# A change to a kernel

A Trainium2 kernel in Tile for eight cores. Each change is traced through the code before it is run; then its result is given, and at the end why.

## The inputs

From the reference program:

~~~python
kernel_name = 'mk_pixart_resid_d2_seqx_r8_27b010'
~~~

The reference program's inputs, by name, type and shape, before any split over the cores:

~~~text
x: bfloat16 [16, 128, 128]
ctx_1024: bfloat16 [16, 128, 128]
condB_tau: bfloat16 [16]
fside_BxS2_0: bfloat16 [16, 128]
L0_xcond_Wq: bfloat16 [128, 128]
L0_xcond_bq: bfloat16 [128]
L0_xcond_Wk: bfloat16 [128, 128]
L0_xcond_bk: bfloat16 [128]
L0_xcond_Wv: bfloat16 [128, 128]
L0_xcond_bv: bfloat16 [128]
L0_xcond_Wo: bfloat16 [128, 128]
L0_xcond_bo: bfloat16 [128]
L0_ffn_Wg: bfloat16 [128, 8]
L0_ffn_W1: bfloat16 [8, 128, 512]
L0_ffn_b1: bfloat16 [8, 512]
L0_ffn_W2: bfloat16 [8, 512, 128]
L0_ffn_b2: bfloat16 [8, 128]
L1_xcond_Wq: bfloat16 [128, 128]
L1_xcond_bq: bfloat16 [128]
L1_xcond_Wk: bfloat16 [128, 128]
L1_xcond_bk: bfloat16 [128]
L1_xcond_Wv: bfloat16 [128, 128]
L1_xcond_bv: bfloat16 [128]
L1_xcond_Wo: bfloat16 [128, 128]
L1_xcond_bo: bfloat16 [128]
L1_ffn_Wg: bfloat16 [128, 8]
L1_ffn_bg: bfloat16 [8]
L1_ffn_W1: bfloat16 [8, 128, 512]
L1_ffn_b1: bfloat16 [8, 512]
L1_ffn_W2: bfloat16 [8, 512, 128]
L1_ffn_b2: bfloat16 [8, 128]
~~~

## The kernel

This version passes the check below.

~~~python
import numpy as np
import ml_dtypes
import concourse.bass as bass
import concourse.tile as tile
from concourse import mybir
from concourse.replica_groups import get_cc_xor_peer_info
BF = mybir.dt.bfloat16
F32 = mybir.dt.float32
I32 = mybir.dt.int32
ACT = mybir.ActivationFunctionType
ALU = mybir.AluOpType
AX = mybir.AxisListType
B8 = ("core_a", "core_b", "hbm")
E = 8
POOL_RS = ("m10", "m11")
SQ8 = 1.0 / float(np.sqrt(8.0))
def input_shard_spec():
    return {
        "x": (B8, None, None),
        "ctx_1024": (B8, None, None),
        "condB_tau": (B8,),
        "fside_BxS2_0": (B8, None),
    }
SEQUENCE = [
    6, 7, 93, 94, 27, 28, 29, 30, 11, 56, 57, 58, 59, 12, 31, 32, 33, 0, 8, 13, 19, 14, 1, 20,
    15, 16, 3, 10, 34, 35, 36, 21, 22, 25, 60, 23, 26, 37, 9, 40, 61, 2, 24, 39, 38, 41, 42, 62,
    4, 5, 63, 64, 65, 66, 68, 43, 44, 45, 46, 47, 67, 17, 69, 70, 50, 51, 48, 72, 18, 53, 52, 73,
    54, 85, 74, 71, 75, 55, 96, 76, 97, 86, 79, 87, 80, 81, 98, 99, 82, 95, 83, 100, 101, 102, 84, 103,
    119, 148, 111, 149, 104, 92, 105, 106, 115, 77, 150, 151, 152, 88, 123, 49, 78, 89, 153, 116, 112, 144, 107, 154,
    155, 108, 109, 156, 113, 110, 124, 120, 132, 117, 158, 157, 159, 114, 133, 118, 163, 127, 121, 122, 90, 136, 128, 145,
    175, 129, 125, 91, 224, 225, 137, 160, 161, 162, 140, 141, 226, 130, 176, 126, 131, 134, 200, 164, 201, 192, 193, 138,
    135, 179, 139, 142, 206, 207, 143, 167, 146, 204, 205, 202, 147, 203, 171, 227, 180, 228, 168, 210, 181, 208, 209, 196,
    211, 165, 229, 166, 184, 230, 231, 169, 170, 188, 232, 233, 172, 173, 174, 234, 235, 236, 217, 177, 178, 185, 186, 189,
    182, 216, 183, 197, 237, 239, 190, 187, 191, 194, 195, 238, 198, 240, 243, 244, 199, 241, 256, 245, 242, 214, 246, 215,
    257, 258, 212, 259, 213, 247, 250, 219, 248, 260, 251, 252, 222, 249, 261, 263, 262, 264, 265, 253, 254, 255, 291, 292,
    267, 293, 294, 270, 266, 268, 272, 295, 296, 218, 297, 269, 273, 271, 298, 299, 274, 275, 276, 279, 220, 277, 278, 310,
    301, 318, 306, 280, 300, 302, 281, 282, 283, 285, 303, 286, 287, 314, 284, 304, 307, 343, 311, 308, 305, 315, 327, 312,
    335, 344, 288, 223, 345, 346, 319, 221, 322, 323, 336, 309, 316, 339, 289, 313, 347, 328, 340, 324, 317, 348, 349, 320,
    321, 325, 350, 351, 352, 358, 359, 353, 331, 354, 326, 355, 329, 330, 332, 370, 356, 357, 374, 362, 360, 361, 379, 363,
    366, 367, 375, 376, 333, 334, 364, 365, 337, 338, 371, 368, 341, 290, 395, 369, 342, 372, 373, 380, 383, 384, 377, 378,
    387, 388, 396, 381, 382, 391, 392, 385, 389, 386, 390, 397, 393, 394,
]
SECOND = {
    12, 14, 16, 33, 36, 85, 87, 92, 102, 116, 129, 154, 181, 205, 213, 265,
}
class Bank:
    def __init__(self, kind, shape, dt, name):
        self.kind, self.shape, self.dt, self.name = kind, shape, dt, name
        self.left, self.slot, self.end, self._t = 0, None, 0.0, None
    def __getitem__(self, i):
        return self._t[i]
class Op:
    def __init__(self, eng, dur, fn, deps, banks, bonus):
        self.eng, self.dur, self.fn, self.deps, self.banks, self.bonus = eng, dur, fn, deps, banks, bonus
        self.users, self.level, self.start, self.end, self.alts, self.rows, self.same = [], 0.0, None, None, [], 128, None
class Order:
    OUT = {"pe": 190.0, "act": 150.0, "dve": 140.0, "pool": 160.0, "dma": 0.0}
    SAME = {"pe": 0.0, "act": 130.0, "dve": 120.0, "pool": 60.0}
    def __init__(self, kinds, name="b"):
        self.name = name
        self.ops, self.last, self.readers, self.kinds = [], {}, {}, kinds
        self.n, self.given = 0, set()
        self.bonus = None
    def bank(self, kind, shape, dt=F32):
        self.n += 1
        return Bank(kind, shape, dt, f"{self.name}{kind}{self.n}")
    def ready(self, key, t):
        o = Op("dma", 0.0, None, [], [], 0.0)
        o.start = o.end = t
        self.last.setdefault(key, []).append(o)
    def op(self, eng, dur, fn, r=(), w=(), banks=(), alts=()):
        deps = []
        for k in list(r) + list(w):
            deps += self.last.get(k, [])
        for k in w:
            deps += self.readers.get(k, [])
        o = Op(eng, dur, fn, list(dict.fromkeys(deps)), list(banks), self.bonus)
        o.alts = list(alts)
        for d in o.deps:
            d.users.append(o)
        for k in r:
            assert k in self.last or k in self.given, k
            self.readers.setdefault(k, []).append(o)
        for k in w:
            self.last.setdefault(k, []).append(o)
            self.readers[k] = []
        for b in banks:
            b.left += 1
        self.ops.append(o)
        return o
    def order(self):
        seen, stack = set(), [(o, False) for o in self.ops]
        while stack:
            o, back = stack.pop()
            if back:
                o.lead = o.bonus if o.bonus is not None else max([u.lead for u in o.users], default=0.0)
                o.level = o.dur + max([u.level + (self.SAME[o.eng] if u.eng == o.eng else self.OUT[o.eng]) for u in o.users], default=0.0)
            elif id(o) not in seen:
                seen.add(id(o))
                stack.append((o, True))
                stack += [(u, False) for u in o.users if id(u) not in seen]
        for o in self.ops:
            o.level += o.lead
        free = {"pe": 0.0, "act": 1500.0, "dve": 800.0, "pool": 5500.0}
        slots = {k: [0.0] * n for k, n in self.kinds.items()}
        todo, done, rows = list(self.ops), [], 128
        while todo:
            cand = []
            for o in todo:
                if any(d.end is None for d in o.deps):
                    continue
                bank_t = 0.0
                for k in slots:
                    need = sum(b.slot is None and b.kind == k for b in o.banks)
                    if need:
                        bank_t = max(bank_t, (sorted(s for s in slots[k] if s is not None) + [1e18] * need)[need - 1])
                if bank_t >= 1e18:
                    continue
                pickd = None
                for eng, dur, fn in [(o.eng, o.dur, o.fn)] + o.alts:
                    t = max(free[eng], bank_t)
                    if eng == "pe" and o.rows != rows:
                        dur += 109.0
                    if eng == "pe" and t < 5000.0:
                        dur *= 1.7
                    for d in o.deps:
                        t = max(t, d.end + (self.SAME[eng] if d.eng == eng else self.OUT[d.eng]))
                    if pickd is None or t + dur < pickd[0] + pickd[2]:
                        pickd = (t, eng, dur, fn)
                cand.append((pickd, o))
            assert cand, "no instruction can be ordered"
            first = min(cand, key=lambda c: c[0][0])
            near = [c for c in cand if c[0][1] == first[0][1] and c[0][0] <= first[0][0] + 20.0]
            (t, eng, dur, fn), o = max(near, key=lambda c: c[1].level)
            for b in o.banks:
                if b.slot is None:
                    b.slot = min((s, i) for i, s in enumerate(slots[b.kind]) if s is not None)[1]
                    slots[b.kind][b.slot] = None
            rows = o.rows if eng == "pe" else rows
            o.eng, o.dur, o.fn, o.start, o.end = eng, dur, fn, t, t + dur
            free[eng] = o.end
            for b in o.banks:
                b.left -= 1
                b.end = max(b.end, o.end + self.OUT[eng])
                if b.left == 0:
                    slots[b.kind][b.slot] = b.end
            todo.remove(o)
            done.append(o)
        return done
    def placed(self, seq, second):
        free = {"pe": 0.0, "act": 1500.0, "dve": 800.0, "pool": 5500.0}
        slots, rows, done = {k: [0.0] * n for k, n in self.kinds.items()}, 128, []
        assert sorted(seq) == list(range(len(self.ops)))
        for i in seq:
            o = self.ops[i]
            if i in second:
                o.eng, o.dur, o.fn = o.alts[0]
            t = free[o.eng]
            for b in o.banks:
                if b.slot is None:
                    when, b.slot = min((s, i) for i, s in enumerate(slots[b.kind]) if s is not None)
                    slots[b.kind][b.slot] = None
                    t = max(t, when)
            if o.eng == "pe":
                o.dur += 109.0 * (o.rows != rows)
                rows = o.rows
            for d in o.deps:
                t = max(t, d.end + ((o.same or self.SAME[o.eng]) if d.eng == o.eng else self.OUT[d.eng]))
            if o.eng == "pe" and t < 5000.0:
                o.dur *= 1.7
            o.start, o.end = t, t + o.dur
            free[o.eng] = o.end
            for b in o.banks:
                b.left -= 1
                b.end = max(b.end, o.end + self.OUT[o.eng])
                if b.left == 0:
                    slots[b.kind][b.slot] = b.end
            done.append(o)
        return done
    def as_recorded(self):
        free = {k: list(range(n)) for k, n in self.kinds.items()}
        for o in self.ops:
            for b in o.banks:
                if b.slot is None:
                    b.slot = free[b.kind].pop(0)
                b.left -= 1
                if b.left == 0:
                    free[b.kind].append(b.slot)
        return self.ops
    def keep_busy(self, done, fn, start, share):
        res, end = [], start
        for o in done:
            if o.eng == "pe":
                stop = end + (o.start - 40.0 - end) * share
                while True:
                    dur = 107.0 if end < 5000.0 else 56.0
                    if end + dur > stop:
                        break
                    f = Op("pe", dur, fn, [], [], 0.0)
                    f.start, f.end = end, end + dur
                    res.append(f)
                    end += dur
                end = max(end, o.end)
            res.append(o)
        return res
def mmc(n):
    return max(25.0, 0.495 * n + 2.5)
def dps(n, ptr=0):
    return (62 + n) * 1.04 + 60 * ptr
def dsb(n, ptr=0):
    return (66 + n) * 1.04 + 60 * ptr
def aps(n, ptr=0):
    return (61 + n) * 0.833 + 93 * ptr
def asb(n, ptr=0):
    return (112 + n) * 0.833 + 93 * ptr
def kernel(tc, ins, outs):
    nc = tc.nc
    out = outs[0]
    pe, dve, act, pool, sp = nc.tensor, nc.vector, nc.scalar, nc.gpsimd, nc.sync
    tab = np.zeros((128, 132), np.float32)
    tab[:, 0:128] = np.eye(128)
    for p in range(128):
        tab[p, 128 + (p % 32) // 8] = 1.0
    tab_d = nc.inline_tensor(tab.astype(ml_dtypes.bfloat16), name="tab")
    KINDS = {"h": 4, "m": 3}
    BASE = {"h": 0, "m": 4, "fill": 7}
    S = Order(KINDS)
    with (
        tc.sbuf_pool(name="w", bufs=1) as wp,
        tc.psum_pool(name="ps", bufs=1) as ps,
        tc.tile_pool(name="dr", bufs=1, space=bass.MemoryType.DRAM) as dp,
        nc.allow_non_contiguous_dma(reason="small bias and per-key tables"),
    ):
        cnt = [0]
        kept, replay, scratch, mark = {}, {}, [], [False]
        def T(shape, dt=BF):
            key = (tuple(shape), dt)
            if key in replay and replay[key]:
                return replay[key].pop(0)
            cnt[0] += 1
            t = wp.tile(shape, dt, name=f"t{cnt[0]}")
            kept.setdefault(key, []).append(t)
            if mark[0]:
                scratch.append(t)
            return t
        KB = 1024
        hw_t, sw_t, q_t, hw_done = [190.0], [1500.0], [0.0], []
        def load(eng, key, out_, in_, nbytes):
            eng.dma_start(out=out_, in_=in_)
            x = max(7.0, nbytes / (330.0 if nbytes > 100 * KB else 180.0))
            if eng is pool:
                issue = sw_t[0]
                sw_t[0] += 520.0
            else:
                issue = hw_t[0]
                if len(hw_done) >= 8:
                    issue = max(issue, hw_done[-8])
                hw_t[0] = issue + 364.0
            st = max(issue + 1000.0, q_t[0])
            q_t[0] = st + x
            if eng is not pool:
                hw_done.append(st + x + 900.0)
            S.ready(key, st + x + 900.0)
        zero = T([128, 128])
        dve.memset(zero[:], 0.0)
        act.preload_act_table_set("natural_log_exp_and_others")
        x0, ctx, tabt = T([128, 2, 128]), T([128, 2, 128]), T([128, 132])
        ident = tabt[:, 0:128]
        WN = ("k", "q", "v", "o")
        wraw = [T([128, 4, 128]) for l in range(2)]
        tau, dlt, rows, dltb = T([128, 2]), T([128, 2]), T([128, 6, 128]), T([128, 2, 128])
        dve.memset(rows[:], 0.0)
        w1, wb, w2, wgr, wgb, b2 = {}, {}, {}, {}, {}, {}
        for l in range(2):
            w1[l], wb[l], w2[l] = T([128, E, 512]), T([128, E, 512]), T([128, E, 4, 128])
            wgr[l], wgb[l], b2[l] = T([128, E]), T([128, E]), T([128, 128])
            dve.memset(wgb[l][96:128], 0.0)
            dve.memset(wgr[l][96:128], 0.0)
            dve.memset(b2[l][:], 0.0)
        load(sp, "x0", x0[:], ins["x"].rearrange("b s d -> s b d"), 64 * KB)
        load(act, "ctx", ctx[:], ins["ctx_1024"].rearrange("b s d -> s b d"), 64 * KB)
        load(sp, "tab", tabt[:], tab_d[:], 33 * KB)
        load(act, "wr0k", wraw[0][:, 0, :], ins["L0_xcond_Wk"][:], 32 * KB)
        load(sp, "tau", tau[:], ins["condB_tau"][:].unsqueeze(0).to_broadcast([128, 2]), 4 * KB)
        load(act, "wr0q", wraw[0][:, 1, :], ins["L0_xcond_Wq"][:], 32 * KB)
        load(sp, "wr0v", wraw[0][:, 2, :], ins["L0_xcond_Wv"][:], 32 * KB)
        load(sp, "dlt", dlt[:], ins["fside_BxS2_0"].rearrange("b s -> s b"), 30 * KB)
        for i, n in enumerate(("bq", "bv", "bo")):
            load(pool, f"{n}0", rows[0:1, i, :], ins[f"L0_xcond_{n}"][:].unsqueeze(0), 256)
        load(sp, "wr0o", wraw[0][:, 3, :], ins["L0_xcond_Wo"][:], 32 * KB)
        for l in range(2):
            load(sp, f"b1{l}", w1[l][127:128], ins[f"L{l}_ffn_b1"][:].unsqueeze(0), 8 * KB)
            load(sp, f"wgr{l}", wgr[l][0:127, :], ins[f"L{l}_ffn_Wg"][0:127, :], 2 * KB)
            load(sp, f"wgb{l}", wgb[l][0:127, :], ins[f"L{l}_ffn_Wg"][127:128, :].to_broadcast([127, E]), 2 * KB)
            if l == 1:
                load(sp, "wgr1", wgr[1][127:128, :], ins["L1_ffn_bg"][:].unsqueeze(0), 16)
            if l == 1:
                load(sp, "dltb", dltb[:], ins["fside_BxS2_0"].rearrange("b s -> (b s)").unsqueeze(0).to_broadcast([128, 256]).rearrange("p (b s) -> p b s", b=2), 64 * KB)
            load(pool if l == 0 else sp, f"b2{l}", b2[l][0:E], ins[f"L{l}_ffn_b2"][:], 2 * KB)
            for up in (True, False):
                for h in range(2):
                    es = slice(4 * h, 4 * h + 4)
                    if up:
                        load(sp, f"w1{l}{h}", w1[l][0:127, es, :], ins[f"L{l}_ffn_W1"][es, 0:127].rearrange("e d f -> d e f"), 508 * KB)
                        load(sp, f"wb{l}{h}", wb[l][0:127, es, :], ins[f"L{l}_ffn_W1"][es, 127:128, :].rearrange("e d f -> d e f").to_broadcast([127, 4, 512]), 508 * KB)
                    else:
                        load(sp, f"w2{l}{h}", w2[l][:, es], ins[f"L{l}_ffn_W2"][es].rearrange("e (p c) d -> p e c d", c=4), 512 * KB)
            if l == 0:
                for i, n in enumerate(WN):
                    load(sp, f"wr1{n}", wraw[1][:, i, :], ins[f"L1_xcond_W{n}"][:], 32 * KB)
                for i, n in enumerate(("bq", "bv", "bo")):
                    load(sp, f"{n}1", rows[0:1, 3 + i, :], ins[f"L1_xcond_{n}"][:].unsqueeze(0), 256)
        ones = T([128, 128])
        epst = T([128, 1], F32)
        dve.memset(ones[:], 0.0)
        dve.memset(ones[0:1], 1.0)
        dve.memset(epst[:], 1e-5)
        half = T([128, 1], F32)
        dve.memset(half[:], -0.5)
        xnm, gbs = {}, {}
        for l in range(2):
            for t in range(2):
                xnm[l, t] = T([128, 128])
                dve.memset(xnm[l, t][:, 127:128], 1.0)
                gbs[l, t] = T([128, 128])
                pool.memset(gbs[l, t][:, E:128], 0.0)
        dltb_s, exact_bufs = None, None
        def evac(dst, src, n, half, **k):
            S.op("dve", dps(n // 2 if half else n), lambda: dve.tensor_copy(dst, src()), alts=[("act", aps(n), lambda: act.copy(dst, src()))], **k)
        exps = []
        def layernorm(tag, xk, xt, xn, w):
            st, mv, lv, rs, xnT = T([128, 6], F32), T([128, 2], F32), T([128, 1], F32), T([128, 1], F32), T([128, 128])
            S.op("dve", 202, lambda: dve.bn_stats(st[:], xt), r=xk, w=[tag + "st"])
            S.op("dve", 75, lambda: dve.bn_aggr(mv[:], st[:]), r=[tag + "st"], w=[tag + "mv"])
            if tag in POOL_RS:
                S.op("dve", 70, lambda: dve.tensor_scalar(lv[:], mv[:, 1:2], 1e-5, None, ALU.add), r=[tag + "mv"], w=[tag + "lv"])
                S.op("pool", 505, lambda: pool.tensor_tensor(rs[:], lv[:], half[:], ALU.pow), r=[tag + "lv"], w=[tag + "rs"])
            else:
                exps.append(S.op("act", 188, lambda: act.activation(lv[:], mv[:, 1:2], ACT.Ln, bias=epst[:]), r=[tag + "mv"], w=[tag + "lv"]))
                exps.append(S.op("act", 94, lambda: act.activation(rs[:], lv[:], ACT.Exp, scale=-0.5), r=[tag + "lv"], w=[tag + "rs"]))
            S.op("dve", 256, lambda: dve.tensor_scalar(xn[:, 0:w], xt[:, 0:w], mv[:, 0:1], rs[:], ALU.subtract, ALU.mult), r=xk + [tag + "rs"], w=[tag + "xn"])
            p = S.bank("m", [128, 128], BF)
            S.op("pe", mmc(128), lambda: pe.transpose(p[:], xn[:], ident), r=[tag + "xn", "tab"], w=[tag + "p"], banks=[p])
            evac(xnT[:], lambda: p[:], 128, 1, r=[tag + "p"], w=[tag + "xnT"], banks=[p])
            return tag + "xnT", xnT
        tau_s, mtau, ed = T([128, 2], F32), T([128, 2, 4], F32), T([128, 2], F32)
        S.op("dve", 70, lambda: dve.tensor_scalar(tau_s[:], tau[:], SQ8, None, ALU.mult), r=["tau"], w=["tau_s"])
        for b in range(2):
            S.op("dve", 131, lambda b=b: dve.tensor_scalar(mtau[:, b, :], tabt[:, 128:132], tau_s[:, b : b + 1], None, ALU.mult), r=["tau_s", "tab"], w=[f"mtau{b}"])
        exps.append(S.op("act", 95, lambda: act.activation(ed[:], dlt[:], ACT.Exp, scale=SQ8), r=["dlt"], w=["ed"]))
        NOK = 66
        off, okt, edlim = T([128, NOK], F32), T([128, NOK]), T([128, 2], F32)
        S.op("pool", 177, lambda: pool.tensor_scalar(edlim[:], ed[:], 1e-13, 1e13, ALU.max, ALU.min), r=["ed"], w=["edlim"])
        S.op("pool", 146, lambda: pool.tensor_tensor(off[:, 64:66], edlim[:], ed[:], ALU.subtract), r=["edlim", "ed"], w=["off"])
        ctxT = T([128, 256])
        p_ctx = S.bank("m", [128, 256], BF)
        for b in range(2):
            S.op("pe", mmc(128), lambda b=b: pe.transpose(p_ctx[:, 128 * b : 128 * b + 128], ctx[:, b, :], ident), r=["ctx", "tab"], w=["ctxp"], banks=[p_ctx])
        evac(ctxT[:], lambda: p_ctx[:], 256, 1, r=["ctxp"], w=["ctxT"], banks=[p_ctx])
        wT = [T([128, 4, 128]) for l in range(2)]
        kz = T([128, 2, 2, 4, 128])
        vA = T([128, 2, 2, 16, 9])
        for l in range(2):
            S.op("dve", 100, lambda l=l: dve.tensor_copy(vA[:, l, :, :, 8], ed[:].unsqueeze(2).to_broadcast([128, 2, 16])), r=["ed"], w=[f"va{l}o"])
        def attn_weights(l):
            S.bonus = None
            for i, n in enumerate(WN):
                p = S.bank("m", [128, 128], BF)
                S.op("pe", mmc(128), lambda p=p, i=i: pe.transpose(p[:], wraw[l][:, i, :], ident), r=[f"wr{l}{n}", "tab"], w=[f"wtp{l}{n}"], banks=[p])
                evac(wT[l][:, i, :], lambda p=p: p[:], 128, 1, r=[f"wtp{l}{n}"], w=[f"wt{l}{n}"], banks=[p])
        def keys_values(l, exact=False):
            for b in range(2):
                p = S.bank("m", [128, 128])
                if not exact:
                    S.op("pe", mmc(128), lambda p=p, b=b: pe.matmul(p[:], wT[l][:, 0, :], ctxT[:, 128 * b : 128 * b + 128], start=True, stop=True), r=[f"wt{l}k", "ctxT"], w=[f"kp{l}{b}"], banks=[p])
                    def by_act(p=p, b=b):
                        for j in range(4):
                            act.activation(kz[:, l, b, j, :], p[:], ACT.Copy, scale=mtau[:, b, j : j + 1])
                    S.op("dve", 602, lambda p=p, b=b: dve.tensor_tensor(kz[:, l, b], p[:].unsqueeze(1).to_broadcast([128, 4, 128]), mtau[:, b, :].unsqueeze(2).to_broadcast([128, 4, 128]), ALU.mult), r=[f"kp{l}{b}", f"mtau{b}"], w=[f"kz{l}{b}"], banks=[p], alts=[("act", 4 * aps(128, 1), by_act)])
                pv = S.bank("m", [128, 128])
                def vmm(pv=pv, b=b):
                    pe.matmul(pv[:], ones[:], rows[:, 3 * l + 1, :], start=True, stop=False)
                    pe.matmul(pv[:], ctxT[:, 128 * b : 128 * b + 128], wT[l][:, 2, :], start=False, stop=True)
                S.op("pe", 2 * mmc(128), vmm, r=[f"wt{l}v", "ctxT", f"bv{l}"], w=[f"vp{l}{b}"], banks=[pv])
                if exact:
                    S.op("act", 251, lambda pv=pv, b=b: act.copy(vA[:, l, b, :, 0:8], pv[:].rearrange("k (h e) -> k h e", e=8)), r=[f"vp{l}{b}"], w=[f"va{l}{b}"], banks=[pv])
                    continue
                S.op("act", 251, lambda pv=pv, b=b: act.activation(vA[:, l, b, :, 0:8], pv[:].rearrange("k (h e) -> k h e", e=8), ACT.Copy, scale=ed[:, b : b + 1]), r=[f"vp{l}{b}", "ed"], w=[f"va{l}{b}"], banks=[pv])
        LEAD = 2500.0
        def attention(l, b, xk, xin, xout, xok, exact=False):
            tag, mark[0] = f"a{l}{b}", True
            S.bonus = LEAD * (1 - b)
            xn = T([128, 128])
            nk, xnT = layernorm(tag, xk, xin, xn, 128)
            q = S.bank("m", [128, 128])
            S.op("pe", mmc(128), lambda: pe.matmul(q[:], rows[:, 3 * l, :], ones[:], start=True, stop=False), r=[f"bq{l}"], w=[tag + "q0"], banks=[q])
            S.op("pe", mmc(128), lambda: pe.matmul(q[:], wT[l][:, 1, :], xnT[:], start=False, stop=True), r=[f"wt{l}q", nk, tag + "q0"], w=[tag + "q"], banks=[q])
            qT, pT = T([128, 128]), T([128, 4, 4, 128])
            evac(qT[:], lambda: q[:], 128, 0, r=[tag + "q"], w=[tag + "qT"], banks=[q])
            scs = [S.bank("h", [128, 4, 128]) for g in range(4)]
            o = S.bank("m", [128, 16, 9])
            def score(gs):
                for j in range(4):
                    for g in gs:
                        r = slice(32 * g, 32 * g + 32)
                        kk = kz[r, l, b, j, :]
                        pe.matmul(scs[g][:, j, :], qT[r, :] if exact else kk, kk if exact else qT[r, :], start=True, stop=True, skip_group_check=True)
            for gs in ((0, 1), (2, 3)):
                S.op("pe", 4 * mmc(128), lambda gs=gs: score(gs), r=[tag + "qT", f"kz{l}{b}"], w=[f"{tag}s{g}" for g in gs], banks=[scs[g] for g in gs]).rows = 32
            for g in range(4):
                if exact:
                    raw, cen, mx, ex = exact_bufs[g % 2]
                    S.op("dve", 600, lambda g=g, raw=raw: dve.tensor_tensor(raw[:], scs[g][:], dltb_s[:, b : b + 1, :].to_broadcast([128, 4, 128]), ALU.add), r=[f"{tag}s{g}", "dltb_s"], w=[f"{tag}raw{g}"], banks=[scs[g]])
                    S.op("dve", 600, lambda raw=raw, mx=mx: dve.reduce_max(mx[:], raw[:], axis=AX.X), r=[f"{tag}raw{g}"], w=[f"{tag}mx{g}"])
                    S.op("dve", 600, lambda raw=raw, cen=cen, mx=mx: dve.tensor_tensor(cen[:], raw[:], mx[:].unsqueeze(2).to_broadcast([128, 4, 128]), ALU.subtract), r=[f"{tag}raw{g}", f"{tag}mx{g}"], w=[f"{tag}cen{g}"])
                    exps.append(S.op("act", 478, lambda cen=cen, ex=ex: act.activation(ex[:], cen[:], ACT.Exp), r=[f"{tag}cen{g}"], w=[f"{tag}ex{g}"]))
                    tp = S.bank("m", [128, 4, 128], BF)
                    def flip(tp=tp, ex=ex):
                        for j in range(4):
                            pe.transpose(tp[:, j, :], ex[:, j, :], ident)
                    S.op("pe", 4 * 66, flip, r=[f"{tag}ex{g}"], w=[f"{tag}tp{g}"], banks=[tp])
                    S.op("act", 478, lambda g=g, tp=tp: act.copy(pT[:, g], tp[:]), r=[f"{tag}tp{g}"], w=[f"{tag}p{g}"], banks=[tp])
                else:
                    exps.append(S.op("act", 478, lambda g=g: act.activation(pT[:, g], scs[g][:], ACT.Exp), r=[f"{tag}s{g}"], w=[f"{tag}p{g}"], banks=[scs[g]]))
            for g in range(4):
                def pv(g=g):
                    for j in range(4):
                        h = 4 * g + j
                        pe.matmul(o[:, h, :], pT[:, g, j, :], vA[:, l, b, h, :], start=True, stop=True, skip_group_check=True)
                S.op("pe", 4 * 26, pv, r=[f"{tag}p{g}", f"va{l}{b}", f"va{l}o"], w=[tag + "o"], banks=[o])
            rd, ao, aoT = T([128, 16, 1], F32), T([128, 16, 8]), T([128, 128])
            S.op("dve", 165, lambda: dve.reciprocal(rd[:], o[:, :, 8:9]), r=[tag + "o"], w=[tag + "rd"], banks=[o])
            if not exact:
                lim, at = T([128, 16], F32), 16 * (2 * l + b)
                S.op("pool", 212, lambda: pool.tensor_scalar(lim[:], rd[:, :, 0], 1e-30, 1e15, ALU.max, ALU.min), r=[tag + "rd"], w=[tag + "lim"])
                S.op("pool", 176, lambda: pool.tensor_tensor(off[:, at : at + 16], lim[:], rd[:, :, 0], ALU.subtract), r=[tag + "lim", tag + "rd"], w=["off"])
            S.op("dve", 202, lambda: dve.tensor_tensor(ao[:], o[:, :, 0:8], rd[:].to_broadcast([128, 16, 8]), ALU.mult), r=[tag + "o", tag + "rd"], w=[tag + "ao"], banks=[o])
            p = S.bank("m", [128, 128], BF)
            S.op("pe", mmc(128), lambda: pe.transpose(p[:], ao[:].rearrange("q h e -> q (h e)"), ident), r=[tag + "ao"], w=[tag + "aop"], banks=[p])
            evac(aoT[:], lambda: p[:], 128, 1, r=[tag + "aop"], w=[tag + "aoT"], banks=[p])
            r = S.bank("m", [128, 128])
            S.op("pe", mmc(128), lambda: pe.matmul(r[:], ones[:], rows[:, 3 * l + 2, :], start=True, stop=False), r=[f"bo{l}", tag + "ao"], w=[tag + "r0"], banks=[r])
            S.op("pe", mmc(128), lambda: pe.matmul(r[:], aoT[:], wT[l][:, 3, :], start=False, stop=True), r=[tag + "aoT", f"wt{l}o", tag + "r0"], w=[tag + "r"], banks=[r])
            S.op("dve", 202, lambda: dve.tensor_tensor(xout, r[:], xin, ALU.add), r=[tag + "r"] + xk, w=[xok], banks=[r])
            mark[0] = False
        wg = {}
        def expert_weights(l):
            S.bonus = None
            for e in range(E):
                def sub(eng, e=e):
                    eng.tensor_tensor(w1[l][0:127, e], w1[l][0:127, e], wb[l][0:127, e], ALU.subtract)
                S.op("pool", 1105, lambda f=sub: f(pool), r=[f"w1{l}{e // 4}", f"wb{l}{e // 4}"], w=[f"we{l}{e}"], alts=[("dve", dsb(256), lambda f=sub: f(dve))] if l == 0 else [])
            wgf = T([128, E], F32)
            wg[l] = T([128, 2, E])
            S.op("pool", 155, lambda: pool.tensor_tensor(wgf[:], wgr[l][:], wgb[l][:], ALU.subtract), r=[f"wgr{l}", f"wgb{l}"], w=[f"wgf{l}"])
            S.op("pool", 130, lambda: pool.tensor_copy(wg[l][:, 0, :], wgf[:]), r=[f"wgf{l}"], w=[f"wgh{l}"])
            S.op("pool", 155, lambda: pool.tensor_tensor(wg[l][:, 1, :], wgf[:], wg[l][:, 0, :], ALU.subtract), r=[f"wgf{l}", f"wgh{l}"], w=[f"wg{l}"])
        def moe(l, t, xk, xin, xout, xok):
            tag, mark[0] = f"m{l}{t}", True
            S.bonus = LEAD * (1 - t)
            nk, xnT = layernorm(tag, xk, xin, xnm[l, t], 127)
            lg = S.bank("m", [128, E])
            def router():
                pe.matmul(lg[:], xnT[:], wg[l][:, 0, :], start=True, stop=False)
                pe.matmul(lg[:], xnT[:], wg[l][:, 1, :], start=False, stop=True)
            S.op("pe", 50, router, r=[nk, f"wg{l}"], w=[tag + "lg"], banks=[lg])
            top, sm, z, u, g0, gat = T([128, 8], F32), T([128, 1], F32), T([128, E], F32), T([128, E], F32), T([128, E], F32), T([128, E], F32)
            gb, gT = gbs[l, t], T([128, 128])
            S.op("dve", 73, lambda: dve.max(top[:], lg[:]), r=[tag + "lg"], w=[tag + "top"], banks=[lg])
            S.op("dve", 69, lambda: dve.tensor_tensor(sm[:], top[:, 0:1], top[:, 1:2], ALU.add), r=[tag + "top"], w=[tag + "sm"])
            S.op("dve", 133, lambda: dve.tensor_scalar(z[:], lg[:], top[:, 1:2], None, ALU.max), r=[tag + "top", tag + "lg"], w=[tag + "z"], banks=[lg])
            if l == 0:
                exps.append(S.op("act", 193, lambda: act.activation(u[:], z[:], ACT.Exp, scale=-2.0, bias=sm[:]), r=[tag + "z", tag + "sm"], w=[tag + "u"]))
                u1 = T([128, E], F32)
                S.op("dve", 73, lambda: dve.tensor_scalar(u1[:], u[:], 1.0, 1e30, ALU.add, ALU.min), r=[tag + "u"], w=[tag + "u1"])
                S.op("dve", 119, lambda: dve.reciprocal(g0[:], u1[:]), r=[tag + "u1"], w=[tag + "g0"])
            else:
                sm2 = T([128, 1], F32)
                S.op("dve", 69, lambda: dve.tensor_scalar(sm2[:], sm[:], -0.5, None, ALU.mult), r=[tag + "sm"], w=[tag + "sm2"])
                S.op("act", 193, lambda: act.activation(u[:], z[:], ACT.Tanh, bias=sm2[:]), r=[tag + "z", tag + "sm2", "gelu"], w=[tag + "u"])
                S.op("dve", 73, lambda: dve.tensor_scalar(g0[:], u[:], 0.5, 0.5, ALU.mult, ALU.add), r=[tag + "u"], w=[tag + "g0"])
            S.op("dve", 138, lambda: dve.scalar_tensor_tensor(gat[:], lg[:], top[:, 1:2], g0[:], ALU.is_ge, ALU.mult), r=[tag + "lg", tag + "top", tag + "g0"], w=[tag + "gat"], banks=[lg])
            w1v = w1[l][:].rearrange("d e (p c) -> d e c p", c=4)
            prev = [xk, xin]
            for e in range(E):
                h = S.bank("h", [128, 4, 128])
                hT = T([128, 4, 128])
                he, ye = f"{tag}h{e}", f"{tag}y{e}"
                def up(h=h, e=e):
                    for c in range(4):
                        pe.matmul(h[:, c, :], w1v[:, e, c, :], xnT[:], start=True, stop=True, skip_group_check=True)
                S.op("pe", 4 * mmc(128), up, r=[nk, f"we{l}{e}", f"b1{l}"], w=[he], banks=[h])
                if l == 1:
                    S.op("act", 478, lambda h=h, hT=hT: act.activation(hT[:], h[:], ACT.Gelu), r=[he, "gelu"], w=[he + "T"], banks=[h])
                else:
                    S.op("act", 478, lambda h=h, hT=hT: act.activation(hT[:], h[:], ACT.Relu), r=[he], w=[he + "T"], banks=[h], alts=[("dve", 598, lambda h=h, hT=hT: dve.tensor_scalar(hT[:], h[:], 0.0, None, ALU.max))])
                y = S.bank("m", [128, 128])
                def down(y=y, hT=hT, e=e):
                    for c in range(4):
                        pe.matmul(y[:], hT[:, c, :], w2[l][:, e, c, :], start=(c == 0), stop=(c == 3), skip_group_check=True)
                S.op("pe", 4 * mmc(128), down, r=[he + "T", f"w2{l}{e // 4}"], w=[ye], banks=[y])
                last = e == E - 1
                acc = None if last else T([128, 128], F32)
                dst = xout if last else acc[:]
                S.op("dve", 263, lambda dst=dst, y=y, e=e, pv=prev[1]: dve.scalar_tensor_tensor(dst, y[:], gat[:, e : e + 1], pv, ALU.mult, ALU.add), r=prev[0] + [ye, tag + "gat"], w=[xok if last else ye + "a"], banks=[y]).same = 200.0
                prev = [[ye + "a"], dst]
                if e == 3:
                    S.op("dve", 73, lambda: dve.tensor_copy(gb[:, 0:E], gat[:]), r=[tag + "gat"], w=[tag + "gb"])
                    gp = S.bank("m", [128, 128], BF)
                    S.op("pe", mmc(128), lambda: pe.transpose(gp[:], gb[:], ident), r=[tag + "gb"], w=[tag + "gp"], banks=[gp])
                    evac(gT[:], lambda: gp[:], 128, 1, r=[tag + "gp"], w=[tag + "gT"], banks=[gp])
                    bp = S.bank("m", [128, 128])
                    S.op("pe", mmc(128), lambda: pe.matmul(bp[:], gT[:], b2[l][:], start=True, stop=True), r=[tag + "gT", f"b2{l}"], w=[tag + "bp"], banks=[bp])
                    nx = T([128, 128], F32)
                    S.op("dve", 202, lambda nx=nx, pv=prev[1]: dve.tensor_tensor(nx[:], bp[:], pv, ALU.add), r=prev[0] + [tag + "bp"], w=[tag + "nx"], banks=[bp])
                    prev = [[tag + "nx"], nx[:]]
            mark[0] = False
        x1, x2, x3 = [[T([128, 128], F32) for t in range(2)] for i in (1, 2, 3)]
        x4 = [T([128, 128]) for t in range(2)]
        onesc, cnts, bad = T([128, 128]), T([128, 1], F32), T([128, 1], I32)
        bads, worst = T([128, 8, 1], I32), T([128, 1], I32)
        again = T([128, 8, 128])
        dve.memset(onesc[:], 1.0)
        flag = []
        def network(exact):
            del exps[:]
            if not exact:
                attn_weights(0)
            keys_values(0, exact)
            for t in range(2):
                attention(0, t, ["x0"], x0[:, t, :], x1[t][:], f"x1{t}", exact)
            if not exact:
                expert_weights(0)
            for t in range(2):
                moe(0, t, [f"x1{t}"], x1[t][:], x2[t][:], f"x2{t}")
            if not exact:
                attn_weights(1)
            keys_values(1, exact)
            if not exact:
                expert_weights(1)
            for t in range(2):
                attention(1, t, [f"x2{t}"], x2[t][:], x3[t][:], f"x3{t}", exact)
            S.ready("gelu", 0.0)
            S.bonus = None
            pre = S.op("act", 1283, lambda: act.preload_act_table_set("gelu_and_others"), w=["gelu"])
            if not exact:
                S.bonus = 1e5
                p = S.bank("m", [128, NOK])
                S.op("dve", 130, lambda: dve.tensor_scalar(okt[:], off[:], 0.0, None, ALU.is_equal), r=["off"], w=["okt"])
                S.op("pe", 50, lambda: pe.matmul(p[:], onesc[:], okt[:], start=True, stop=True), r=["okt"], w=["okp"], banks=[p])
                S.op("dve", 130, lambda: dve.reduce_sum(cnts[:], p[:], axis=AX.X), r=["okp"], w=["cnts"], banks=[p])
                S.op("dve", 70, lambda: dve.tensor_scalar(bad[:], cnts[:], -1.0, float(128 * NOK), ALU.mult, ALU.add), r=["cnts"], w=["bad"])
                S.op("pool", 1000, lambda: cc.remote_dma_broadcast_einops(bads[:], bad[:], remote_sem=cc.sems[2], repeat="R p f -> S p R f"), r=["bad"], w=["sent"])
                S.bonus = None
            for t in range(2):
                moe(1, t, [f"x3{t}"], x3[t][:], x4[t][:], f"x4{t}")
            if not exact:
                S.bonus = 1e6
                S.op("pool", 2500, lambda: cc.wait_inc(cc.sems[2], 16, acquire=[bads[:]]), r=["sent", "m11rs"], w=["bads"])
                S.op("dve", 430, lambda: dve.reduce_max(worst[:], bads[:, :, 0], axis=AX.X), r=["bads"], w=["worst"])
                S.op("pe", 300, lambda: flag.append(nc.values_load(worst[0:1], min_val=0, max_val=128 * NOK)), r=["worst"], w=["flag"])
                S.bonus = None
            for o_ in exps:
                pre.deps.append(o_)
                o_.users.append(pre)
        def emit(order):
            for o_ in order:
                for b in o_.banks:
                    if b._t is None:
                        b._t = ps.tile(b.shape, b.dt, name=b.name, offset=2048 * (BASE[b.kind] + b.slot))
                o_.fn()
        network(False)
        every = [dp.tile([8, 128, 128], BF, name=f"every{t}", addr_space="Local") for t in range(2)]
        ahead = dp.tile([8, 128, 1], I32, name="ahead", addr_space="Local")
        for t in range(2):
            sp.dma_start(out=every[t][:].rearrange("b s d -> (b s d)").rearrange("(p c) -> p c", p=128), in_=w2[1][:, 0:2].rearrange("p e c d -> p (e c d)"))
        fill_t = ps.tile([128, 512], F32, name="fill", offset=2048 * BASE["fill"])
        def fill():
            pe.matmul(fill_t[:, 0:128], zero[:], zero[:], start=True, stop=True)
        def fallback():
            nonlocal S, dltb_s, exact_bufs
            with tc.If(flag[0] > 0):
                S = Order(KINDS, "f")
                S.given = {"x0", "tab", "ctxT", "dltb", *(f"{k}{l}" for l in range(2) for k in ("bq", "bv", "bo", "wg", "b1", "b2")), *(f"wt{l}{n}" for l in range(2) for n in WN), *(f"we{l}{e}" for l in range(2) for e in range(E)), *(f"w2{l}{h}" for l in range(2) for h in range(2)), *(f"kz{l}{b}" for l in range(2) for b in range(2))}
                for key, ts in kept.items():
                    replay[key] = [t_ for t_ in ts if t_ in scratch]
                dltb_s = T([128, 2, 128], F32)
                exact_bufs = [(T([128, 4, 128], F32), T([128, 4, 128], F32), T([128, 4], F32), T([128, 4, 128])) for i in range(2)]
                S.op("dve", 300, lambda: dve.tensor_scalar(dltb_s[:], dltb[:], SQ8, None, ALU.mult), r=["dltb"], w=["dltb_s"])
                for l in range(2):
                    S.op("dve", 100, lambda l=l: dve.memset(vA[:, l, :, :, 8], 1.0), w=[f"va{l}o"])
                act.preload_act_table_set("natural_log_exp_and_others")
                network(True)
                emit(S.as_recorded())
                cc.remote_dma_broadcast_einops(again[:], x4[0][:], remote_sem=cc.sems[3], repeat="R p f -> S p R f")
                cc.wait_inc(cc.sems[3], 16, acquire=[again[:]])
                sp.dma_start(out=out.rearrange("(r t) s d -> t s r d", t=2)[0], in_=again[:])
        def exchange(cc, t, sem, first):
            for arm in tc.SwitchCoreId([mybir.EngineType.Pool]):
                rank = arm.logical % 8
                route = [get_cc_xor_peer_info(arm.logical - rank + r, r, node_id_4=arm.node_id_4) for r in range(8)]
                if rank:
                    to = route[rank]
                    if not first:
                        cc.remote_dma(ahead[rank], bad[:], remote_sem=sem, pid=to.peer_pid, routing_id=to.peer_routing_id, dma_engine_mask=to.peer_dma_mask)
                    cc.remote_dma(every[t][rank], x4[t][:], remote_sem=sem, pid=to.peer_pid, routing_id=to.peer_routing_id, dma_engine_mask=to.peer_dma_mask)
                else:
                    if first:
                        cc.wait_entry_barrier(synchronizes=[every[0][:], every[1][:]])
                    arrivals = sum(bin(route[r].peer_dma_mask).count("1") for r in range(1, 8))
                    cc.wait_inc(sem, arrivals if first else 2 * arrivals, acquire=[every[t][:]] if first else [every[t][:], ahead[:]])
            rows_of = out.rearrange("(r t) s d -> t r s d", t=2)[t]
            act.dma_start(out=rows_of[0], in_=x4[t][:])
            sp.dma_start(out=rows_of[1:8], in_=every[t][1:8])
        order = S.keep_busy(S.placed(SEQUENCE, SECOND), fill, 500.0, 1.0)
        first_send = next(i for i, o_ in enumerate(order) if o_ in S.last["sent"])
        with tc.manual_schedule():
            emit(order[:first_send])
        with tc.collective(replica_groups=[list(range(8))], shared_outs=[every[0][:], every[1][:], ahead[:], bads[:], again[:]], sems=4) as cc:
            with tc.manual_schedule():
                emit(order[first_send:])
            exchange(cc, 0, cc.sems[0], True)
            fallback()
            exchange(cc, 1, cc.sems[1], False)
~~~

## The check

Each version is built for the chip and then run in the instruction-level simulator with its race detector on. The run must end, and the outputs must be finite and agree with the reference within bounds. A version can fail by a data race, a semaphore race, a deadlock, NaN or inf, wrong values, a read of memory that it has not written, or a refusal by the build. The simulator fills memory that was never written with NaN and refuses most reads of bytes that still belong to an earlier tile. Tile gives a tile its slot at its first write; tiles of one tag take their slots in the order in which the code first writes them, while other ready work may be reordered; a deadlock over slots is found when the kernel is built. The race detector takes semaphore waits and drains, with what follows from them, as order. Queue order serves between TensorE's matmuls and transposes, except in the row-tile case below; on another engine it does not order a compute instruction's write after an earlier compute instruction's read, whatever the distance. It also counts as data races, when nothing orders them, two engines on one PSUM bank and 32-partition quadrant, reads included; two matmuls from different row tiles of one tiling mode into one bank and quadrant; and two Pool instructions in which different Q7 cores both read or both write the same 16 partitions, the cores being counted from each operand's start partition. A wait on an engine's compute instruction covers its earlier compute instructions. Most reads of SBUF or PSUM bytes last written under another tensor's name are refused, padding included.

## Change 1, to the kernel above

~~~diff
--- before.py
+++ after.py
@@ -22,26 +22,26 @@
         "fside_BxS2_0": (B8, None),
     }
 SEQUENCE = [
-    6, 7, 93, 94, 27, 28, 29, 30, 11, 56, 57, 58, 59, 12, 31, 32, 33, 0, 8, 13, 19, 14, 1, 20,
-    15, 16, 3, 10, 34, 35, 36, 21, 22, 25, 60, 23, 26, 37, 9, 40, 61, 2, 24, 39, 38, 41, 42, 62,
-    4, 5, 63, 64, 65, 66, 68, 43, 44, 45, 46, 47, 67, 17, 69, 70, 50, 51, 48, 72, 18, 53, 52, 73,
-    54, 85, 74, 71, 75, 55, 96, 76, 97, 86, 79, 87, 80, 81, 98, 99, 82, 95, 83, 100, 101, 102, 84, 103,
-    119, 148, 111, 149, 104, 92, 105, 106, 115, 77, 150, 151, 152, 88, 123, 49, 78, 89, 153, 116, 112, 144, 107, 154,
-    155, 108, 109, 156, 113, 110, 124, 120, 132, 117, 158, 157, 159, 114, 133, 118, 163, 127, 121, 122, 90, 136, 128, 145,
-    175, 129, 125, 91, 224, 225, 137, 160, 161, 162, 140, 141, 226, 130, 176, 126, 131, 134, 200, 164, 201, 192, 193, 138,
-    135, 179, 139, 142, 206, 207, 143, 167, 146, 204, 205, 202, 147, 203, 171, 227, 180, 228, 168, 210, 181, 208, 209, 196,
-    211, 165, 229, 166, 184, 230, 231, 169, 170, 188, 232, 233, 172, 173, 174, 234, 235, 236, 217, 177, 178, 185, 186, 189,
-    182, 216, 183, 197, 237, 239, 190, 187, 191, 194, 195, 238, 198, 240, 243, 244, 199, 241, 256, 245, 242, 214, 246, 215,
-    257, 258, 212, 259, 213, 247, 250, 219, 248, 260, 251, 252, 222, 249, 261, 263, 262, 264, 265, 253, 254, 255, 291, 292,
-    267, 293, 294, 270, 266, 268, 272, 295, 296, 218, 297, 269, 273, 271, 298, 299, 274, 275, 276, 279, 220, 277, 278, 310,
-    301, 318, 306, 280, 300, 302, 281, 282, 283, 285, 303, 286, 287, 314, 284, 304, 307, 343, 311, 308, 305, 315, 327, 312,
-    335, 344, 288, 223, 345, 346, 319, 221, 322, 323, 336, 309, 316, 339, 289, 313, 347, 328, 340, 324, 317, 348, 349, 320,
-    321, 325, 350, 351, 352, 358, 359, 353, 331, 354, 326, 355, 329, 330, 332, 370, 356, 357, 374, 362, 360, 361, 379, 363,
-    366, 367, 375, 376, 333, 334, 364, 365, 337, 338, 371, 368, 341, 290, 395, 369, 342, 372, 373, 380, 383, 384, 377, 378,
-    387, 388, 396, 381, 382, 391, 392, 385, 389, 386, 390, 397, 393, 394,
+    27, 28, 6, 7, 56, 57, 29, 30, 58, 8, 11, 59, 31, 0, 1, 2, 12, 13, 32, 14, 33, 19, 60, 20,
+    15, 34, 3, 9, 10, 16, 35, 36, 25, 26, 61, 62, 21, 22, 93, 94, 95, 37, 39, 63, 64, 23, 40, 17,
+    38, 41, 43, 44, 42, 65, 24, 66, 68, 45, 46, 47, 18, 50, 69, 67, 72, 4, 51, 52, 53, 70, 54, 55,
+    71, 96, 73, 5, 74, 75, 76, 97, 98, 79, 48, 99, 88, 82, 80, 81, 83, 87, 77, 100, 86, 85, 101, 102,
+    84, 148, 111, 112, 103, 104, 149, 106, 105, 150, 151, 115, 123, 90, 136, 152, 107, 108, 109, 110, 119, 153, 124, 113,
+    154, 89, 132, 116, 127, 114, 155, 156, 157, 158, 120, 117, 133, 49, 118, 163, 78, 128, 159, 137, 121, 91, 167, 92,
+    125, 129, 130, 122, 140, 224, 225, 226, 160, 134, 126, 164, 161, 141, 131, 144, 145, 162, 138, 202, 135, 139, 203, 142,
+    168, 143, 171, 172, 165, 166, 146, 147, 204, 205, 200, 175, 179, 169, 188, 201, 227, 208, 184, 180, 228, 170, 176, 229,
+    218, 230, 209, 181, 231, 173, 174, 177, 185, 210, 211, 196, 232, 192, 182, 234, 233, 178, 235, 236, 186, 183, 187, 189,
+    190, 191, 237, 193, 194, 197, 239, 240, 198, 238, 241, 214, 216, 195, 199, 256, 257, 243, 244, 242, 245, 206, 207, 246,
+    212, 258, 247, 259, 260, 261, 250, 215, 263, 251, 248, 213, 262, 264, 253, 252, 254, 265, 266, 219, 268, 269, 217, 267,
+    270, 255, 291, 292, 293, 294, 221, 272, 295, 296, 297, 273, 274, 271, 275, 276, 298, 306, 318, 279, 299, 300, 220, 280,
+    281, 302, 285, 307, 301, 277, 331, 282, 283, 284, 343, 303, 304, 310, 311, 314, 308, 344, 345, 305, 322, 312, 222, 327,
+    323, 315, 316, 319, 324, 328, 335, 336, 309, 346, 347, 348, 249, 278, 313, 286, 320, 349, 317, 325, 287, 358, 288, 289,
+    332, 359, 350, 351, 321, 352, 353, 354, 355, 362, 363, 326, 356, 357, 223, 339, 329, 330, 366, 367, 340, 374, 360, 370,
+    361, 333, 371, 334, 379, 375, 376, 364, 365, 337, 338, 368, 369, 341, 342, 290, 395, 372, 383, 377, 387, 380, 381, 373,
+    378, 391, 384, 385, 388, 389, 396, 397, 392, 393, 382, 386, 390, 394,
 ]
 SECOND = {
-    12, 14, 16, 33, 36, 85, 87, 92, 102, 116, 129, 154, 181, 205, 213, 265,
+    12, 14, 16, 33, 36, 81, 85, 87, 90, 181, 201, 205, 213, 265, 324,
 }
 class Bank:
     def __init__(self, kind, shape, dt, name):
@@ -187,19 +187,32 @@
                 if b.left == 0:
                     free[b.kind].append(b.slot)
         return self.ops
-    def keep_busy(self, done, fn, start, share):
+    def keep_busy(self, done, fn, start):
+        held = {}
+        for o in done:
+            for b in o.banks:
+                at = held.setdefault((b.kind, b.slot), [])
+                if not at or at[-1][2] is not b:
+                    if all(x[2] is not b for x in at):
+                        at.append((o.start, b.end, b))
         res, end = [], start
-        for o in done:
+        for o in sorted(done, key=lambda o: o.start):
             if o.eng == "pe":
-                stop = end + (o.start - 40.0 - end) * share
-                while True:
-                    dur = 107.0 if end < 5000.0 else 56.0
-                    if end + dur > stop:
-                        break
-                    f = Op("pe", dur, fn, [], [], 0.0)
-                    f.start, f.end = end, end + dur
-                    res.append(f)
-                    end += dur
+                stop, dur = o.start - 40.0, 107.0 if end < 5000.0 else 66.0
+                n = int((stop - end) / dur)
+                if n > 0:
+                    free = []
+                    for kind, num in self.kinds.items():
+                        for slot in range(num):
+                            at = held.get((kind, slot), [])
+                            before = max([e for t, e, b in at if t < o.start and b not in o.banks], default=0.0)
+                            if before <= max(end - 200.0, 0.0):
+                                free.append((before, kind, slot))
+                    if free:
+                        before, kind, slot = min(free)
+                        f = Op("pe", n * dur, lambda kind=kind, slot=slot, n=n: fn(kind, slot, n), [], [], 0.0)
+                        f.start, f.end = end, end + n * dur
+                        res.append(f)
                 end = max(end, o.end)
             res.append(o)
         return res
@@ -222,8 +235,8 @@
     for p in range(128):
         tab[p, 128 + (p % 32) // 8] = 1.0
     tab_d = nc.inline_tensor(tab.astype(ml_dtypes.bfloat16), name="tab")
-    KINDS = {"h": 4, "m": 3}
-    BASE = {"h": 0, "m": 4, "fill": 7}
+    KINDS = {"h": 4, "m": 4}
+    BASE = {"h": 0, "m": 4}
     S = Order(KINDS)
     with (
         tc.sbuf_pool(name="w", bufs=1) as wp,
@@ -574,9 +587,11 @@
         ahead = dp.tile([8, 128, 1], I32, name="ahead", addr_space="Local")
         for t in range(2):
             sp.dma_start(out=every[t][:].rearrange("b s d -> (b s d)").rearrange("(p c) -> p c", p=128), in_=w2[1][:, 0:2].rearrange("p e c d -> p (e c d)"))
-        fill_t = ps.tile([128, 512], F32, name="fill", offset=2048 * BASE["fill"])
-        def fill():
-            pe.matmul(fill_t[:, 0:128], zero[:], zero[:], start=True, stop=True)
+        fills = []
+        def fill(kind, slot, n):
+            fills.append(ps.tile([128, 128], F32, name=f"fill{len(fills)}", offset=2048 * (BASE[kind] + slot)))
+            for i in range(n):
+                pe.matmul(fills[-1][:], zero[:], zero[:], start=True, stop=True)
         def fallback():
             nonlocal S, dltb_s, exact_bufs
             with tc.If(flag[0] > 0):
@@ -612,7 +627,7 @@
             rows_of = out.rearrange("(r t) s d -> t r s d", t=2)[t]
             act.dma_start(out=rows_of[0], in_=x4[t][:])
             sp.dma_start(out=rows_of[1:8], in_=every[t][1:8])
-        order = S.keep_busy(S.placed(SEQUENCE, SECOND), fill, 500.0, 1.0)
+        order = S.keep_busy(S.placed(SEQUENCE, SECOND), fill, 500.0)
         first_send = next(i for i, o_ in enumerate(order) if o_ in S.last["sent"])
         with tc.manual_schedule():
             emit(order[:first_send])
~~~

### Trace

1. Hunks, in order.
- `SEQUENCE` is a new permutation of 398 op indices. `SECOND` is a new set of ops that take their second engine.
- `keep_busy` loses `share`. It builds `held`, sorts ops by start, and puts one block of n filler matmuls into a bank it judges free.
- `KINDS["m"]` goes from 3 to 4, and the `fill` base at bank 7 is gone.
- `fill(kind, slot, n)` creates a new PSUM tile per block, [128, 128] fp32, at `2048 * (BASE[kind] + slot)`.
- The call drops its last argument.

2. Banks. "h" is 0 to 3 and "m" is 4 to 7, eight banks of 2 KiB in all. The filler tile is 512 B per partition, inside one bank. `zero` is written by `dve.memset(zero[:], 0.0)` before use. The operands are bf16 SBUF in and fp32 PSUM out, legal for TensorE. Space and operands close.

3. Index map for `SEQUENCE`.
- 0 to 10 are tables and context, 11 to 18 the first weights, 19 to 26 keys and values.
- 27 to 55 is attention (0,0): 34 and 35 are q, 37 and 38 scores, 39 to 42 Exp, 43 to 46 the pv products into `o`, 47 `rd`, 50 `ao`, 51 its transpose, 53 and 54 `r`.
- 56 to 84 is attention (0,1), with 66 and 67 scores, 68 to 71 Exp, 72 to 75 pv.
- The last index is 397, which agrees with 398 ops.

4. Does the new sequence respect dependences at the front? Op 20 needs 19 and 1, both earlier. 37 needs 36 and 20. 43 needs 39, 22 and 9. 66 needs 65 and 24. 54 needs 52, 18 and 53. These close.

5. Can sorting by start reverse a dependence? In `placed`, `t = max(t, d.end + ...)` and every duration is positive, so a user starts strictly after its producer. A reused bank's first op has `t = max(t, when)` with `when` equal to the old `b.end`. The order is preserved across engines. `sent` is reached through `first_send`, and only `sent` and the op that depends on it name `cc`. Closed.

6. Which slots does `keep_busy` call free? The line is `before = max([e for t, e, b in at if t < o.start and b not in o.banks], default=0.0)`. A bank first touched by `o` itself has `t == o.start`, so `t < o.start` already excludes it. The second condition therefore acts only where `o` is a later op on a bank that has already been written. Such banks exist: `q` (34 then 35), `o` (43, 44, 45, 46) and `r` (53 then 54). For these the live tile is ignored and its slot can count as free. Whether it is ever picked depends on `min(free)`.

7. First trips: up to op 37 no "h" slot has been used, so ("h", 0) has `before` 0.0 and sorts ahead of any "m" entry. Between 34 and 35 a filler would go to h0. Between 63 and 64, h2 is still untouched, with 0.0. Both `q` cases here are harmless.

8. Op 44. PE order is 37, 63, 64, 23, 17, 38, 43, 44. Let 37 end at T, with T near 5.9 µs. Exp 39 then runs from about T+190 to T+668, and Exp 40 to about T+1146. 38 ends near T+746. 43 waits for 39 plus 150, starts near T+818, and lasts 104 + 109 for the row change, ending near T+1031. 44 waits for 40 plus 150, near T+1296. So `n = int((1296 - 40 - 1031) / 66)` = 3, and a filler block is inserted between 43 and 44.

9. The slot chosen there. In sequence order the four "m" slots hold q of (0,1) (63), kp (23), the weight transpose (17) and `o` (43). `o` took the slot left over, whose last tenant ended before these evacuations, about T+340 at the latest, because op 22 precedes 39 on ScalarE. For op 44 that slot's `before` is this old value, since the live `o` is skipped. The q slot ends near T+769 (65), and kp and the weight transpose later. h0 ends near T+818, and h1 to h3 are still held. `min(free)` gives `o`'s own slot. The estimates carry some slack, so a second place is wanted.

10. Ops 73, 74 and 75 come with little else on PE: the sequence has 72, 51, 53, 54, 73, 74, 75. Exps 69, 70 and 71 are 478 ns apart and each pv takes 104, so gaps of roughly 330 ns after the 40 ns margin give n near 5. `o` of (0,1) was allotted at 72 to the earliest-freed "m" slot by `min((s, i) ...)`, so ignoring the live `o` leaves the smallest `before` among the "m" slots. The "h" slots end with 68 onward, later than the evacuation that freed that slot. The choice is again the bank that holds a live `o`. This one does not hang on tens of nanoseconds.

11. The `r` case, 53 then 54: h0, freed after 68, may well be earlier than `r`'s slot, so this place can be harmless. It is not needed.

12. What happens at the collision. `fill` calls `ps.tile(..., offset=...)` at an offset where `o` is live, and the filler's first write needs that slot. `o` still has later users in the emitted order: the remaining pv matmuls on the same PE queue, then `rd` and `ao`. `o`'s slot is released only after all its accessors. The filler matmul therefore waits for pv matmuls that `tc.manual_schedule()` keeps behind it on the same queue: a cycle. Were the write let through instead, it would put zeros over columns 0 to 127 of `o`'s 144, and `rd` would read bytes last written under the name `fill...`. The Trainium skill's PSUM page says a `first_mm` matmul clears the bank's written-bits without any guard or error, so hardware would not stop it either.

13. Remaining places. Fillers in slots whose tenant is done only wait for its release, and the following tile's first writer is PE as well, so queue order serves. `as_recorded` with four "m" slots in the fallback only adds room. The fallback builds no fillers.

14. Weighing: the exemption `b not in o.banks` puts filler tiles into the live `o` banks of the attention, fixed at build time by the static timing model. The first thing met should be the slot cycle when the kernel is built. A refused read under another tile's name is the second possibility, and wrong values the third. The forecast is a deadlock over the PSUM slot.

Verdict before the run: it deadlocks (chance of passing: 12 in 100).

### Result

The version deadlocked.

~~~text
concourse.bass_interp.DeadlockException: Deadlock detected!
Tile fill4_524 (needed by I-525, InstMatmult from kernel.py::594) is waiting for a slot of tag 'offset=8192 bytes=2048 bufs=1 align_bytes=32' of pool 'ps' (bufs=1); all of that tag's slots are held by bm16_517.
If the tiles on a line above must be live at the same time, raise bufs= for their tag or give some of them another tag.
If tiles on the same bytes must be live at the same time, give one of them other bytes, for example with offset= or a larger ring window.
Core 0, ins I-526, InstMatmult from kernel.py::594 deadlocked waiting for instruction I-525, InstMatmult from kernel.py::594 to start in instruction I-526
Core 0, ins I-527, InstMatmult from kernel.py::594 deadlocked waiting for instruction I-526, InstMatmult from kernel.py::594 to start in instruction I-527
Core 0, ins I-528, InstMatmult from kernel.py::442 deadlocked waiting for instruction I-527, InstMatmult from kernel.py::594 to start in instruction I-528
Core 0, ins I-529, InstMatmult from kernel.py::442 deadlocked waiting for instruction I-528, InstMatmult from kernel.py::442 to start in instruction I-529
Core 0, ins I-530, InstMatmult from kernel.py::442 deadlocked waiting for instruction I-529, InstMatmult from kernel.py::442 to start in instruction I-530
Core 0, ins I-534, InstMatmult from kernel.py::420 deadlocked waiting for instruction I-531, InstMatmult from kernels/tile_own_4
~~~

## Trying a fix

Steps 8 and 9 found it. `bm16` is the sixteenth bank, `o` of attention (0,0); offset 8192 is bank 4, "m" slot 0. The three fillers I-525 to I-527 are n = 3 ahead of op 44's I-528. `b not in o.banks` brought it about; the message is cut.

~~~diff
--- before.py
+++ after.py
@@ -206,5 +206,5 @@
                         for slot in range(num):
                             at = held.get((kind, slot), [])
-                            before = max([e for t, e, b in at if t < o.start and b not in o.banks], default=0.0)
+                            before = max([e for t, e, b in at if t < o.start], default=0.0)
                             if before <= max(end - 200.0, 0.0):
                                 free.append((before, kind, slot))
~~~

A live bank now counts with its final `b.end`, which exceeds `end - 200.0`, so `q`, `o` and `r` are all excluded. A slot that stays free has every accessor emitted earlier and its next tenant not before `o`. Removing candidates adds no PSUM tile beyond eight banks. The remaining risk is a hidden fault: full-array fillers directly before 32-row scores in one "h" bank, or the new sequence itself. A pass is likely. Chance of passing: 80 in 100.

The patched version passed the check.

The run confirms that without the exemption the version builds and passes; it ran no chip, and shows neither which slots the fillers now take nor how many remain. The patch cures the fault. It gives up only fillers aimed at a bank the following PE op still uses; elsewhere borrowing of "h" and "m" slots stays. The feared full-array filler before 32-row scores raised no report.

## Why change 1 failed

The rule that decides the case: a slot stays held until its tile's last accessor, so filler work on a queue that `tc.manual_schedule()` keeps in order may take it only where no remaining accessor of the tile living there is kept behind it on that queue or depends on work that is. It comes from the message's waiting-for-a-slot line together with Tile's release rule. Before the change the fillers wrote one tile at `BASE["fill"]`, bank 7, which no op's bank could take, so no computed free time was needed.

On a chip. The build stops while the instructions are being ordered, so no program exists and nothing reaches a chip.

The trace in hindsight. The forecast was right. Steps 8, 9 and 12 decided it. Step 10's estimate of the gaps proves false. PE takes 54 ahead of 73, and 54 waits through 46, 47, 50, 51 and 52, so with the printed durations 73 and 74 follow it without a gap; only before 75 is there room, for about two fillers and not five. The result settles step 9's open margin: the slot chosen was `o`'s own. Step 10's second place, which leaves op 75, was not reached; the build stopped before it. The patched version does not have it, since the same deletion counts the live tile there too. Step 12's alternatives, wrong values or a refused read, did not arise.

To carry over. When filler work borrows PSUM slots by a computed free time, check ops that come back to a bank already written: any term that exempts the op's own banks can place the filler on a live accumulator ahead of that accumulator's remaining users.
